# A change to a kernel

A Trainium2 kernel in raw Bass. Each change is traced through the code before it is run; then its result is given, and at the end why.

## The inputs

From the reference program:

~~~python
kernel_name = 'mk_xattn_ffn_d4_seqx_r8_a59b2f'
~~~

The reference program's inputs, by name, type and shape:

~~~text
x: float32 [32, 128, 128]
ctx_1024: float32 [32, 128, 128]
L0_xattn_Wg: float32 [128, 8]
L0_xattn_bg: float32 [8]
L0_xattn_W1: float32 [8, 128, 512]
L0_xattn_b1: float32 [8, 512]
L0_xattn_W2: float32 [8, 512, 128]
L0_xattn_b2: float32 [8, 128]
L0_ffn_centroids: float32 [8, 128]
L0_ffn_routing_bias: float32 [8]
L0_ffn_Wfc_r: float32 [8, 512, 128]
L0_ffn_Wproj_r: float32 [8, 128, 512]
L0_ffn_Wfc_sh: float32 [2, 512, 128]
L0_ffn_Wproj_sh: float32 [2, 128, 512]
L1_xattn_Wq: float32 [128, 128]
L1_xattn_bq: float32 [128]
L1_xattn_Wk: float32 [128, 128]
L1_xattn_bk: float32 [128]
L1_xattn_Wv: float32 [128, 128]
L1_xattn_bv: float32 [128]
L1_xattn_Wo: float32 [128, 128]
L1_xattn_bo: float32 [128]
L1_ffn_gate_w: float32 [8, 128]
L1_ffn_fc1_w: float32 [8, 512, 128]
L1_ffn_fc1_b: float32 [8, 1, 512]
L1_ffn_fc2_w: float32 [8, 512, 128]
L1_ffn_fc2_b: float32 [8, 1, 128]
L2_xattn_w_concat: float32 [128, 128]
L2_ffn_weight: float32 [128, 128]
L2_ffn_bias: float32 [128]
L3_xattn_Wq: float32 [16, 128, 8]
L3_xattn_Wk: float32 [16, 128, 8]
L3_xattn_Wv: float32 [16, 128, 8]
L3_xattn_Wo: float32 [128, 128]
L3_ffn_router_w: float32 [32, 128]
L3_ffn_router_bias: float32 [32]
L3_ffn_gate_w: float32 [32, 128, 128]
L3_ffn_up_w: float32 [32, 128, 128]
L3_ffn_down_w: float32 [32, 128, 128]
L3_ffn_sgate_w: float32 [512, 128]
L3_ffn_sup_w: float32 [512, 128]
L3_ffn_sdown_w: float32 [128, 512]
~~~

## The kernel

This version passes the check below. Parts that the changes do not touch are left out, as marked.

~~~python
from contextlib import ExitStack
import numpy as np
import concourse.bass as bass
from concourse import mybir
F32 = mybir.dt.float32
F32R = mybir.dt.float32r
BF16 = mybir.dt.bfloat16
F16 = mybir.dt.float16
FP8 = mybir.dt.float8e4
U32 = mybir.dt.uint32
I32 = mybir.dt.int32
ALU = mybir.AluOpType
ACT = mybir.ActivationFunctionType
AX = mybir.AxisListType
D = 128
TILES = 32
N = TILES * D
CH = 512
CHUNKS = N // CH
# ... lines 20 to 27 left out
GROUPS = HEADS // 4
# ... lines 29 to 36 left out
        self.sem, self.base, self.per, self.slots = sem, base, per, slots
        self.credit = per * slots
    def done(self, i):
        return i * self.per + (self.base + self.per * (1 + self.slots))
# ... lines 41 to 44 left out
        self.sem, self.count = sem, 0
# ... lines 46 to 53 left out
    def sb(self, name, shape, dt=F32, ctx=None):
        return (ctx or self.ctx).enter_context(self.nc.sbuf_tensor(name, shape, dt))
    def ps(self, name, ctx, shape=(128, CH), dt=F32):
        return ctx.enter_context(self.nc.psum_tensor(name, list(shape), dt))
    def counter(self, name, items, per=1, slots=2):
        if name not in self.counters:
            made = sum(n not in SOFTWARE for n in (*self.counters, *self.idle))
            if name not in self.idle and (name in SOFTWARE or made < SEMAPHORES):
                self.idle[name] = [self.ctx.enter_context(self.nc.semaphore(f"s_{name}")), 0]
            old = name if name in self.idle else next(n for n in self.idle if n not in SOFTWARE)
            self.counters[name] = self.idle.pop(old)
        sem, base = self.counters[name]
        self.counters[name][1] += (items + slots) * per
        return Counter(sem, base, per, slots)
# ... lines 68 to 74 left out
def cols(i, n=CH):
    return bass.ds(i * n, n)
# ... lines 77 to 85 left out
        stage = k.sb("ctx_stage", [128, 2, CH], F32, here)
# ... lines 87 to 94 left out
        kept = k.counter("kept", CHUNKS)
# ... lines 96 to 198 left out
        psa = [k.ps(f"{name}_psa{u}", here) for u in range(2)]
        psb = [k.ps(f"{name}_psb{u}", here) for u in range(2)]
# ... lines 201 to 213 left out
        turned = k.counter("turned", CHUNKS * turns, slots=4)
# ... lines 215 to 218 left out
        kept = k.counter("kept", CHUNKS * bool(router or quant))
# ... lines 220 to 445 left out
DW = D + PAY
# ... lines 447 to 450 left out
LAST_TILES = 96
# ... lines 452 to 454 left out
CUT = 63
# ... lines 456 to 461 left out
def route_phase(k, name, E, top, logits, rule, blocks, size=CH, bias=None, cap=None):
# ... lines 463 to 468 left out
    with ExitStack() as here:
# ... lines 470 to 478 left out
        before = k.sb(f"{name}_before", [128, 128], BF16, here)
# ... lines 480 to 506 left out
        shifted = k.counter("shifted", curves)
        curved = k.counter("curved", curves)
# ... lines 509 to 562 left out
        def _(pe):
# ... lines 564 to 567 left out
            for b in range(banks):
                lo, hi = b * per, min(E, b * per + per)
# ... lines 570 to 708 left out
def moe_phase(k, name, kind, E, top, blocks, w_dram, bias=None, shared=0, fixed=0):
    nc = k.nc
    FT = 4
    WC = 2 * FT * D
    UP = FT * D
    HB = 2 * CH
    B = 256
    TPB = B // D
# ... lines 717 to 721 left out
    ROWS_IN = 6
    OUT = 4
    with ExitStack() as here:
        raw = k.sb(f"{name}_raw", [128, RAW, WC], F32, here)
        xr = k.select[:, :2 * ROWS_IN * TPB * DW].bitcast(F32).rearrange("p (s t d) -> p s t d", s=ROWS_IN, d=DW)
        xt = k.sb(f"{name}_xt", [128, 2, B], F32, here)
        hf = k.sb(f"{name}_hf", [128, 2, HB], F32, here)
        yr = k.sb(f"{name}_yr", [128, OUT, TPB, D], F32, here)
# ... lines 730 to 734 left out
        pst = k.ps(f"{name}_pst", here)
        if shared:
# ... lines 737 to 745 left out
            first = k.counter("first_product", 2 * steps)
            acted = k.counter("acted", 2 * steps)
            hsplit = k.counter("h_split", 2 * steps)
            second = k.counter("second_product", steps)
# ... lines 750 to 755 left out
        x_in = [k.counter(f"x_in{v}", -(-(blocks - v) // ROWS_IN), 16, slots=0) for v in range(ROWS_IN)]
        y_out = [k.counter(f"y_out{v}", -(-(blocks - v) // OUT), 16 * TPB, slots=0) for v in range(OUT)]
        placed = k.counter("rows_placed", blocks, slots=0)
        link = k.chain("dve_steps")
        turned = k.counter("x_turned", blocks, slots=0)
        kept = k.counter("x_kept", blocks, slots=0)
# ... lines 762 to 821 left out
        def _(pe):
# ... lines 823 to 862 left out
            def turn(b):
# ... lines 864 to 868 left out
                last.then_inc(turned.sem, 1)
# ... lines 870 to 904 left out
        def _(act):
            def shared_curve(t):
                for p in range(2):
                    act.wait_ge(first.sem, first.done(2 * t + p))
                    act.wait_ge(hsplit.sem, hsplit.free(2 * t + p))
                    act.wait_ge(second.sem, second.free(t))
# ... lines 911 to 915 left out
            if shared:
                act.nop().then_inc(acted.sem, acted.credit)
                for n in range(shared):
                    act.wait_ge(s_in.sem, s_in.done(n))
                    act.activation(wh[:, n], raw[:, n], ACT.Copy).then_inc(high.sem, 1)
# ... lines 921 to 938 left out
        def _(dve):
# ... lines 940 to 945 left out
            def evacuate(o):
                dve.wait_ge(second.sem, second.done((o + 1) * shared - 1))
# ... lines 948 to 969 left out
            def keep_x(b):
                dve.wait_ge(turned.sem, turned.done(b))
                if b >= 2:
                    dve.wait_ge(b_first.sem, b_first.done(2 * (b - 2) + 1))
                dve.tensor_copy(xt[:, b % 2], pst[:, :B]).then_inc(kept.sem, 1)
            def place(b):
                row = xr[:, b % ROWS_IN]
                mine = slice(b * TPB, b * TPB + TPB)
                dve.wait_ge(x_in[b % ROWS_IN].sem, x_in[b % ROWS_IN].done(b // ROWS_IN))
# ... lines 979 to 983 left out
            def keep_rows(b):
                v = load_of(b) % RAW
                dve.wait_ge(b_second.sem, b_second.done(b))
                if b >= OUT:
                    dve.wait_ge(y_out[b % OUT].sem, y_out[b % OUT].done(b // OUT - 1))
# ... lines 989 to 992 left out
                else:
                    dve.tensor_copy(yr[:, b % OUT], src).then_inc(b_out.sem, 1)
# ... lines 995 to 1002 left out
def gated_phase(k, name, E, top, w_dram, shared, choice, out):
    nc = k.nc
    WC = 3 * D
    UP = 2 * D
    HALF = TILES // 2
    NT = LAST_TILES
    NP = NT // 2
    steps = CHUNKS * shared
    STEP = 5
    LOAD = 8
    AHEAD = 2
    XIN, YOUT, GOT = 6, 4, 4 * TPC
    HROWS = HALF * top
    with ExitStack() as here:
        wres = k.arena[:, :E * WC]
# ... lines 1018 to 1021 left out
        hl = k.sb(f"{name}_hl", [128, 4, CH], F32R, here)
        ys = k.sb(f"{name}_ys", [128, 2, CH], F32, here)
        kept_rows = k.sb(f"{name}_kept", [128, Choice.WORDS], F32, here)
        raw = k.sb(f"{name}_raw", [128, WC], F32, here)
# ... lines 1026 to 1035 stand in the diff
        last_norm = choice.last
# ... lines 1037 to 1045 stand in the diff
        xhigh = k.counter("columns_high", CHUNKS, slots=0)
        xsplit = k.counter("columns_split", CHUNKS, slots=0)
        whigh = k.counter("shared_high", shared, slots=0)
        wlow = k.counter("shared_low", shared, slots=0)
        first = k.counter("first_product", steps)
# ... lines 1051 to 1054 left out
        second = k.counter("second_product", steps, slots=4)
        evac = k.counter("y_evacuated", CHUNKS)
        zturned = k.counter("y_turned", CHUNKS)
# ... lines 1058 to 1080 stand in the diff
            c, m = divmod(g, TPC * top)
            j, t = divmod(m, TPC)
            return c * TPC + t, j
        @block.sync
        def _(sp):
            def fetch(q):
                if q % NP == 0:
# ... lines 1088 to 1094 stand in the diff
                fetch(q)
            for q in range(2 * NP):
                if q + XIN < 2 * NP:
                    fetch(q + XIN)
                if 20 <= q < 20 + 5 * shared and q % 5 == 0:
                    n = (q - 20) // 5
# ... lines 1101 to 1107 stand in the diff
                sp.wait_ge(finished.sem, finished.done(c))
                sp.dma_start(out[:, cols(c)], k.X[:, cols(c)]).then_inc(stored.sem, 16)
            sp.wait_ge(stored.sem, stored.done(CHUNKS - 1))
        @block.gpsimd
        def _(pool):
            for m in range(HROWS):
# ... lines 1114 to 1120 stand in the diff
            pool.wait_ge(last_norm.turned.sem, last_norm.turned.done(CHUNKS - 1))
            for h in range(2):
                for v in range(YOUT):
                    pool.wait_ge(y_out[v].sem, y_out[v].done(((h + 1) * NP - 1 - v) // YOUT))
                for g in range(h * HALF * top, (h + 1) * HALF * top):
# ... lines 1126 to 1128 left out
                    pool.indirect_dma_start(got[g % GOT], None, k.out_rows[:(h + 1) * NT * D],
                                            bass.IndirectOffsetOnAxis(ap=k.sent_to[:, j, i:i + 1], axis=0)) \
                        .then_inc(gathered[g % GOT // 2].sem, 16)
        @block.tensor
        def _(pe):
            for s in (first, second, zturned):
                pe.nop().then_inc(s.sem, s.credit)
            def up(t):
# ... lines 1137 to 1144 left out
                done.then_inc(first.sem, 1)
            def down(t):
# ... lines 1147 to 1151 left out
                mm3(pe, psy[o % 2], wh[:, n, w], wl[:, n, w], hh[:, t % 4], hl[:, t % 4],
                    start=n == 0, stop=n == shared - 1).then_inc(second.sem, 1)
            def turn_back(o):
                pe.wait_ge(evac.sem, evac.done(o))
                pe.wait_ge(zout.sem, zout.free(o))
                for i in range(TPC):
                    done = pe.transpose(psz[:, D * i:D * i + D], ys[:, o % 2, D * i:D * i + D], k.ident[:])
                done.then_inc(zturned.sem, 1)
            def shared_steps(lo, hi):
                for t in range(lo, lo + AHEAD):
                    up(t)
                for t in range(lo, hi):
                    if t + AHEAD < hi:
                        up(t + AHEAD)
                    if t > lo and t % shared == 0:
                        turn_back(t // shared - 1)
                    down(t)
                turn_back(hi // shared - 1)
            expert = {}
            def expert_places(n):
                _, found = nc.values_load_multi_w_load_instructions(
# ... lines 1173 to 1206 stand in the diff
                    last_norm.turn(pe, c, psn)
                if (c := chunk_at(n, 40)) is not None:
                    choice.router_product(pe, c, psn)
                if (c := chunk_at(n, 42)) is not None:
                    pe.wait_ge(choice.logits_kept.sem, choice.logits_kept.done(c))
                    choice.rank(pe, c, psn)
                if n == 73:
                    pe.wait_ge(choice.ranks_taken.sem, choice.ranks_taken.done(CHUNKS - 1))
                    choice.spread_table(pe, 1, psn)
# ... lines 1216 to 1227 stand in the diff
            for s in (gated, hhigh):
                act.nop().then_inc(s.sem, s.credit)
            def split_columns(c):
                act.activation(k.xn[:, 0, cols(c)], k.columns[:, 1, cols(c)], ACT.Copy).then_inc(xhigh.sem, 1)
            def curve(t):
                act.wait_ge(first.sem, first.done(t))
                act.wait_ge(hidden.sem, hidden.free(t))
                act.activation(gate[:, t % 2], psu[t % 2][:, :CH], ACT.Silu).then_inc(gated.sem, 1)
            def high(t):
                act.wait_ge(hidden.sem, hidden.done(t))
                act.wait_ge(second.sem, second.free(t))
                act.activation(hh[:, t % 4], hf[:, t % 2], ACT.Copy).then_inc(hhigh.sem, 1)
            def shared_steps(lo, hi):
                for t in range(lo, lo + AHEAD):
                    curve(t)
                    if t == lo:
                        high(t)
                for t in range(lo, hi):
                    if t + AHEAD < hi:
# ... lines 1247 to 1279 stand in the diff
            def choose_early(n):
                if (c := chunk_at(n, 40)) is not None:
                    choice.keep_columns(act, c, psn)
                if (c := chunk_at(n, 37)) is not None:
                    last_norm.inverse_root(act, c)
# ... lines 1285 to 1292 stand in the diff
            for s in (hidden, hsplit, evac, zout):
                dve.nop().then_inc(s.sem, s.credit)
            def split_columns(c):
                dve.wait_ge(xhigh.sem, xhigh.done(c))
                dve.tensor_tensor(k.xn[:, 1, cols(c)], k.columns[:, 1, cols(c)], k.xn[:, 0, cols(c)].bitcast(F32), ALU.subtract) \
                    .then_inc(xsplit.sem, 1)
            def weigh():
                gates = k.gates[:, :top]
                dve.wait_ge(exped.sem, exped.done(0))
                link(dve, dve.tensor_reduce(red[:], gates.rearrange("p j t -> p t j"), AX.X, ALU.add))
                link(dve, dve.tensor_scalar(red[:], red[:], 1e-12, None, ALU.max))
                link(dve, dve.reciprocal(red[:], red[:]))
                link(dve, dve.tensor_tensor(gates, gates, red[:].unsqueeze(1).to_broadcast([128, top, TILES]), ALU.mult))
            def split_weights(n):
                dve.wait_ge(whigh.sem, whigh.done(n))
                dve.tensor_tensor(wl[:, n], raw[:], wh[:, n].bitcast(F32), ALU.subtract).then_inc(wlow.sem, 1)
            def choose(n, slot):
                if slot == 0 and n - 34 < TILES:
                    last_norm.statistics(dve, (n - 34) // TPC, (n - 34) % TPC, 1)
                choice.choose(dve, n, slot, psn)
# ... lines 1313 to 1320 left out
            def evacuate(o):
                dve.wait_ge(second.sem, second.done((o + 1) * shared - 1))
# ... lines 1323 to 1338 left out
            def shared_steps(lo, hi, rows=None):
# ... lines 1340 to 1343 left out
                for t in range(lo, hi):
# ... lines 1345 to 1353 left out
                    if rows is not None and t >= rows:
                        for m in range(2 * (t - rows), 2 * (t - rows) + 2):
                            add_row(HROWS + m)
                evacuate(hi // shared - 1)
                add_shared(hi // shared - 1)
            def add_row(g):
                i, j = place_of(g)
                c = i // TPC
                dve.wait_ge(gathered[g % GOT // 2].sem, gathered[g % GOT // 2].done(g // GOT))
                if j > 0:
                    dve.wait_ge(weighed.sem, weighed.done(g - TPC))
                if c in sharing:
                    dve.wait_ge(zout.sem, zout.done(c))
                add = dve.scalar_tensor_tensor(k.X[:, cols(i, D)], got[g % GOT], k.gates[:, j, i:i + 1],
                                               k.X[:, cols(i, D)], ALU.mult, ALU.add)
                add.then_inc(weighed.sem, 1)
# ... lines 1370 to 1401 stand in the diff
            for g in range(HROWS + 2 * (steps - 3), 2 * HROWS):
                add_row(g)
def attention_phase(k, name, kind, w_q=None, w_k=None, w_v=None, w_o=None, b_q=None, b_k=None, b_v=None, b_o=None,
# ... lines 1405 to 1412 left out
    with ExitStack() as here:
# ... lines 1414 to 1439 left out
        pst = [] if stable else [k.ps(f"{name}_pst{g}", here) for g in range(2)]
        pso = [k.ps(f"{name}_pso{u}", here) for u in range(2)]
        psm = k.ps(f"{name}_psm", here)
        psr = k.ps(f"{name}_psr", here)
# ... lines 1444 to 1461 left out
        curve = k.counter("curve", GROUPS * TILES)
        shift = k.counter("shift", (GROUPS - stable) * TILES)
        fronted = k.counter("own_shift", TILES, slots=0) if stable else None
        exped = k.counter("exped", GROUPS * TILES)
# ... lines 1466 to 1622 left out
        def _(pe):
# ... lines 1624 to 1687 left out
            def turn(i, j):
                pe.wait_ge(onorm.sem, onorm.done(batch(i, j)))
                pe.transpose(psr[:, :D], ost[:, j % 2], k.ident[:]).then_inc(oturned.sem, 1)
            def out(i, j):
                pe.wait_ge(otaken.sem, otaken.done(batch(i, j)))
                pe.matmul(psr[:, D:2 * D], ot[:, j % 2], wo[:], start=True, stop=True,
                                    skip_group_check=True).then_inc(oproj.sem, 1)
# ... lines 1695 to 1774 left out
        def _(dve):
# ... lines 1776 to 1786 left out
            def chunk_piece(i, u, q):
# ... lines 1788 to 1813 left out
                if q == 0:
                    dve.wait_ge(mov_out.sem, mov_out.free(c))
                    hi, lo, ready = mov[:, 0], mov[:, 1], mov_ready
                else:
                    dve.wait_ge(stat_out.sem, stat_out.free(c))
                    hi, lo, ready = flat[:, 0], flat[:, 1], stat_ready
# ... lines 1820 to 1839 left out
            def back(i, j, g):
# ... lines 1841 to 1885 left out
    def __init__(self, k, name, ctx, xhat, tiles=TILES, by_act=False, kept=None):
# ... lines 1887 to 1903 left out
        self.turned = k.counter(f"{name}_turned", CHUNKS, slots=0)
# ... lines 1905 to 1975 left out
        self.turned = k.counter("nd_turned", CHUNKS, slots=0)
# ... lines 1977 to 2000 left out
def chunk_at(n, shift):
    if (n - shift) % TPC == 0 and 0 <= (n - shift) // TPC < CHUNKS:
        return (n - shift) // TPC
    return None
# ... lines 2005 to 2010 left out
class Choice:
# ... lines 2012 to 2015 left out
        kept = Kept(k.kept)
# ... lines 2017 to 2025 left out
        self.ones, self.ahead = (kept.take(D // 2).bitcast(BF16) for _ in range(2))
# ... lines 2027 to 2052 left out
        self.last = LastNorm(k, self.shift, self.rows, self.sent, earlier)
# ... lines 2054 to 2058 left out
        self.shifted = k.counter("shifted", CHUNKS, slots=0)
# ... lines 2060 to 2079 left out
        k, last = self.k, self.last
# ... lines 2081 to 2098 left out
    def rank(self, pe, c, psn):
# ... lines 2100 to 2102 left out
        for mask, at in ((self.ahead, 0), (self.ones, D)):
            for j in range(TOP):
                done = pe.matmul(psn[:, at:at + D], mask, self.picks[c % 2][:, j], start=j == 0, stop=j == TOP - 1,
                                 skip_group_check=True)
# ... lines 2107 to 2117 left out
    def choose(self, dve, n, slot, psn):
        k, E, link, last, by_tile, every_tile = self.k, self.E, self.link, self.last, self.by_tile, self.every_tile
# ... lines 2120 to 2182 left out
        for first, shift, slots in ((0, 44, (3, 4)), (2, 46, (2, 3))):
# ... lines 2184 to 2203 left out
def stream_phase(k, name, wo_first, ctx_tok, quant, w_q, w_k, w_v, wo_second, router, w_experts):
# ... lines 2205 to 2216 left out
    with ExitStack() as here:
        ring = k.sb(f"{name}_ring", [128, SLOTS, GROUPS, 4, 2 * D], F32R, here)
        k.kept = k.sb("kept", [128, Choice.WORDS], F32, here)
        choice = Choice(k)
# ... lines 2221 to 2249 left out
        psr = k.ps(f"{name}_psr", here)
        psn = k.ps(f"{name}_psn", here)
        before = ChunkNorm(k, "na", None, xh4, kept=choice.norm_area)
        middle = ChunkNorm(k, "nb", here, xh5, by_act=True)
        after = ChunkNorm(k, "nc", here, xh6)
# ... lines 2255 to 2276 left out
        product = k.counter("quant_product", CHUNKS, slots=0)
# ... lines 2278 to 2305 left out
        last = choice.last
# ... lines 2307 to 2419 left out
        def _(pool):
# ... lines 2421 to 2472 left out
            def item(n):
# ... lines 2474 to 2498 left out
                if (c := chunk_at(n, 7)) is not None:
                    pool.wait_ge(eighth.sem, eighth.done(c))
                    if c >= 1:
                        pool.wait_ge(product.sem, product.done(c - 1))
# ... lines 2503 to 2511 left out
            def choose(n):
                if (c := chunk_at(n, 38)) is not None:
                    last.normalise(pool, c)
                for m in range((n - SENT_FROM) * PER_ITEM, (n + 1 - SENT_FROM) * PER_ITEM):
                    if 0 <= m < SENDS:
                        choice.send(pool, m)
# ... lines 2518 to 2524 left out
        def _(pe):
# ... lines 2526 to 2533 left out
            def turn_norm(norm, kind, c):
                norm_bank()
                norm.turn(pe, c, psn)
                held.append((kind, c))
            def quant_product(c):
                norm_bank()
                pe.wait_ge(half_x.sem, half_x.done(c))
                for t in range(TPC):
                    last = pe.matmul(psn[:, D * t:D * t + D], x16[:, D * t:D * t + D], wq[:], start=True, stop=True,
                                     skip_group_check=True)
                last.then_inc(product.sem, 1)
                held.append(("quant", c))
            def choose(n):
                if n == 57:
                    norm_bank()
                    choice.spread_table(pe, 0, psn)
                    held.append(("table", 0))
                if (c := chunk_at(n, 39)) is not None and n < CUT:
                    turn_norm(last, "last", c)
                if (c := chunk_at(n, 40)) is not None:
                    norm_bank()
                    choice.router_product(pe, c, psn)
                    held.append(("logits", c))
                if (c := chunk_at(n, 42)) is not None:
                    norm_bank()
                    choice.rank(pe, c, psn)
                    held.append(("ranks", c))
# ... lines 2561 to 2596 left out
            def shifted(n, g):
# ... lines 2598 to 2630 left out
            def turn(n):
                pe.wait_ge(onorm.sem, onorm.done(n))
                pe.transpose(psr[:, :D], ost[:, n % 2], k.ident[:]).then_inc(oturned.sem, 1)
            def out(n):
                pe.wait_ge(otaken.sem, otaken.done(n))
                pe.matmul(psr[:, D:2 * D], ot[:, n % 2], wo[:, n // TILES], start=True, stop=True,
                          skip_group_check=True).then_inc(oproj.sem, 1)
# ... lines 2638 to 2641 left out
            def item(n):
                more, behind = n + 1 < ITEMS, n > 0
                if more:
                    scores(n + 1, 0)
                    scores(n + 1, 1)
                if behind:
# ... lines 2648 to 2655 stand in the diff
                if more:
                    scores(n + 1, 2)
                shifted(n, 1)
                if behind:
# ... lines 2660 to 2665 stand in the diff
                    turn(n - 1)
                if (c := chunk_at(n, 7)) is not None:
                    turn_norm(middle, "middle", c)
                shifted(n, 3)
                if behind:
                    out(n - 1)
                if (c := chunk_at(n, 13)) is not None:
                    turn_norm(after, "after", c)
                if (c := chunk_at(n, 8)) is not None:
                    quant_product(c)
                choose(n)
# ... lines 2677 to 2696 left out
        def _(act):
            nc.scalar.preload_act_table_set("natural_log_exp_and_others")
            def choose_early(n):
                if (c := chunk_at(n, 40)) is not None:
                    act.wait_ge(stat_out[c % 2].sem, stat_out[c % 2].done((CHUNKS + c) // 2))
                    choice.keep_columns(act, c, psn[:])
                if (c := chunk_at(n, 37)) is not None:
                    last.inverse_root(act, c)
            def choose_late(n):
                if (c := chunk_at(n, 38)) is not None:
                    if c == 0:
                        act.wait_ge(added_rows.sem, added_rows.done(4 * (CHUNKS - 2) - 1))
                        act.wait_ge(before.turned.sem, before.turned.done(CHUNKS - 1))
                        act.wait_ge(product.sem, product.done(CHUNKS - 1))
                        act.wait_ge(ffn_added.sem, ffn_added.done(CHUNKS - 1))
                    last.scale(act, c)
            def own_rows(s):
                act.activation(ring[ROWS:, slot_of(s)].rearrange("p g h q -> p (g h) q"), spread(own[ROWS:], 2 * D),
                               ACT.Copy).then_inc(owned.sem, 1)
            def high(norm, done, c, free=None):
                act.wait_ge(norm.turned.sem, norm.turned.done(c))
                if free is not None:
                    act.wait_ge(free.sem, free.done(c // 2))
                act.activation(k.xn[:, 0, cols(c)], psn[:], ACT.Copy).then_inc(done.sem, 1)
            def chunk_piece(n):
# ... lines 2722 to 2726 left out
                if q == TURN:
                    act.wait_ge(padded.sem, padded.done(2 * (BPC * (C - 2) + BPC - 1) + 1))
                    act.activation(vx[:, C % 2].rearrange("p b d -> p (b d)"), psm[:], ACT.Copy).then_inc(piece_out.sem, 1)
# ... lines 2730 to 2735 left out
                act.activation(tmp[:, int(q == VALUES)], psm[:], ACT.Copy).then_inc(piece_out.sem, 1)
# ... lines 2737 to 2742 left out
            def curve(n, g):
                act.wait_ge(fit.sem, fit.done(GROUPS * n + g))
                if n >= 2:
                    act.wait_ge(values.sem, values.done(n - 2))
                act.activation(prob[:, n % 2, g], psx[g % 2][:], ACT.Exp, scale=scale).then_inc(probs.sem, 1)
            def take_raw(n):
# ... lines 2749 to 2751 left out
                act.activation(oraw[:, n % 2], pso[:, 2 * D * (n % 2):2 * D * (n % 2) + 2 * D], ACT.Copy) \
                    .then_inc(rawtaken.sem, 1)
            def take(n):
# ... lines 2755 to 2757 left out
                act.activation(ot[:, n % 2], psr[:, :D], ACT.Copy).then_inc(otaken.sem, 1)
            def item(n):
                more, behind = n + 1 < ITEMS, n > 0
                if behind:
# ... lines 2762 to 2771 stand in the diff
                    after.inverse_root(act, c)
                choose_early(n)
                if behind:
                    take(n - 1)
                curve(n, 3)
# ... lines 2777 to 2783 left out
                if (c := chunk_at(n, 8)) is not None:
                    act.wait_ge(product.sem, product.done(c))
                    if c >= 1:
                        act.wait_ge(ffn_added.sem, ffn_added.done(c - 1))
                    act.activation(o16, psn[:], ACT.Copy).then_inc(rounded.sem, 1)
# ... lines 2789 to 2808 left out
        def _(dve):
            def choose(n, slot):
                if slot == 0 and 0 <= n - 34 < TILES:
                    dve.wait_ge(xadded.sem, xadded.done(n - 2))
                    last.statistics(dve, (n - 34) // TPC, (n - 34) % TPC, 1)
                if n == 41 and slot == 1:
                    dve.wait_ge(choice.router_in.sem, choice.router_in.done(1))
                    dve.wait_ge(choice.ready.sem, choice.ready.done(0))
                    dve.wait_ge(half_x.sem, half_x.done(CHUNKS - 1))
                    dve.wait_ge(eighth.sem, eighth.done(CHUNKS - 1))
                    dve.wait_ge(middle.turned.sem, middle.turned.done(CHUNKS - 1))
                    dve.wait_ge(added_rows.sem, added_rows.done(4 * (CHUNKS - 2) - 1))
                if n == 42 and slot == 0:
                    dve.wait_ge(after.turned.sem, after.turned.done(CHUNKS - 1))
                choice.choose(dve, n, slot, psn)
# ... lines 2824 to 2848 left out
            def add(n):
                x = k.X[:, cols(n % TILES, D)]
                dve.wait_ge(oproj.sem, oproj.done(n))
                dve.tensor_tensor(x, x, psr[:, D:2 * D], ALU.add).then_inc(xadded.sem, 1)
# ... lines 2853 to 2866 left out
            def aside(n, slot):
                choose(n, slot)
                if slot == 0 and 0 <= n - 2 < TILES:
                    dve.wait_ge(xadded.sem, xadded.done(n - 2))
                    middle.statistics(dve, (n - 2) // TPC, (n - 2) % TPC, 1)
                if slot == 1:
                    if (c := chunk_at(n, 14)) is not None:
                        low(after, high6, low6, c)
                    if (c := chunk_at(n, 9)) is not None:
                        dve.wait_ge(rounded.sem, rounded.done(c))
                        dve.wait_ge(biased.sem, biased.done(c))
                        dve.tensor_tensor(k.X[:, cols(c)], k.X[:, cols(c)], o16, ALU.add).then_inc(ffn_added.sem, 1)
                    if (c := chunk_at(n, 10)) is not None:
                        after.statistics(dve, c, 2, 2)
                if slot == 2:
                    if (c := chunk_at(n, -8)) is not None and c >= 2:
                        dve.wait_ge(added_rows.sem, added_rows.done(4 * (c - 2) + 3))
                        before.statistics(dve, c, 2, 2)
                    if (c := chunk_at(n, 9)) is not None:
                        dve.wait_ge(ffn_added.sem, ffn_added.done(c))
                        after.statistics(dve, c, 0, 2)
                    if (c := chunk_at(n, -9)) is not None and c >= 3:
                        dve.wait_ge(added_rows.sem, added_rows.done(4 * (c - 2) + 1))
                        before.statistics(dve, c, 0, 2)
                if slot == 3 and (c := chunk_at(n, -6)) is not None and c >= 2:
                    low(before, high4, low4, c)
                if slot == 3 and (c := chunk_at(n, 7)) is not None:
                    dve.wait_ge(middle.turned.sem, middle.turned.done(c))
                    if c >= 1:
                        dve.wait_ge(half_x.sem, half_x.done(c - 1))
                    dve.tensor_copy(x8, psn[:], saturate=False).then_inc(eighth.sem, 1)
# ... lines 2898 to 2941 left out
def network(nc, a, out):
    with ExitStack() as ctx:
# ... lines 2944 to 2950 left out
        k.ident = k.sb("ident", [D, D])
        k.sent_to = k.sb("sent_to", [128, TOP, TILES], U32)
        k.gates = k.sb("gates", [128, TOP, TILES])
# ... lines 2954 to 3003 left out
        choice = stream_phase(k, "a2", a["L2x_Wo"], a["ctx_tok"], (a["L2f_wT"], a["L2f_b"]),
# ... lines 3005 to 3007 left out
def _lay_out(v):
# ... lines 3009 to 3011 left out
    def first(w):
        return w.transpose(1, 0, 2)
    def second(w):
# ... lines 3015 to 3061 left out
~~~

## The check

Each version is built for the chip and then run in the instruction-level simulator with its race detector on. The run must end, and the outputs must be finite and agree with the reference within bounds. A version can fail by a data race, a semaphore race, a deadlock, NaN or inf, wrong values, a read of memory that it has not written, or a refusal by the build. The simulator fills memory that was never written with NaN and refuses most reads of bytes that still belong to an earlier tile.

## Change 1, to the kernel above

~~~diff
--- before.py
+++ after.py
@@ -1026,10 +1026,9 @@
         gate = k.sb(f"{name}_gate", [128, 2, CH], F32, here)
         hf = k.sb(f"{name}_hf", [128, 2, CH], F32, here)
         xr = k.sb(f"{name}_xr", [128, XIN, 2, D], F32, here)
-        xt = k.sb(f"{name}_xt", [128, 2, D], F32, here)
-        curved = k.sb(f"{name}_curved", [128, 2, D], F32, here)
-        hrow = k.sb(f"{name}_hrow", [128, 3, D], F32, here)
-        ht = k.sb(f"{name}_ht", [128, 2, D], F32, here)
+        xt = k.sb(f"{name}_xt", [128, 2, UP], F32, here)
+        curved = k.sb(f"{name}_curved", [128, 2, UP], F32, here)
+        ht = k.sb(f"{name}_ht", [128, 2, UP], F32, here)
         yr = k.sb(f"{name}_yr", [128, YOUT, 2, D], F32, here)
         red = k.sb(f"{name}_red", [128, TILES], F32, here)
         got = [choice.rows[v // TPC][:, v % TPC] for v in range(GOT)]
@@ -1037,9 +1036,9 @@
         psa = [k.ps(f"{name}_psa{u}", here, (128, 2 * CH)) for u in range(2)]
         psb = [k.ps(f"{name}_psb{u}", here, (128, 2 * CH)) for u in range(2)]
         psu, psy, psz = psa, [b[:, :CH] for b in psb], psb[0][:, CH:]
-        pst, psr = psb[0][:, :D], [b[:, CH:CH + D] for b in psb]
+        pst, psr = psb[0][:, :UP], [b[:, CH:CH + UP] for b in psb]
         psn = psb[1][:, :CH]
-        psg, psh = [a[:, :UP] for a in psa], [a[:, CH:CH + D] for a in psa]
+        psg = [a[:, :CH] for a in psa]
         link = k.chain("dve_steps")
         exped = k.counter("curved", 1, slots=0)
         w_in = k.counter("shared_in", shared, 16, slots=0)
@@ -1058,23 +1057,21 @@
         zout = k.counter("y_kept", CHUNKS, slots=1)
         x_in = [k.counter(f"x_in{v}", 2 * NP // XIN, 16, slots=0) for v in range(XIN)]
         y_out = [k.counter(f"tile_out{v}", 2 * NP // YOUT, 16, slots=0) for v in range(YOUT)]
-        turned = k.counter("x_turned", 2 * NT, slots=0)
-        kept = k.counter("x_kept", 2 * NT, slots=0)
-        product = k.counter("tile_first", 2 * NT, slots=0)
-        silu = k.counter("tile_curved", 2 * NT, slots=0)
-        rows_done = k.counter("tile_hidden", 2 * NT, slots=0)
-        hturned = k.counter("tile_turned", 2 * NT, slots=0)
-        hkept = k.counter("tile_kept", 2 * NT, slots=0)
-        last = k.counter("tile_second", 2 * NT, slots=0)
-        ykept = k.counter("tile_rows", 2 * NT, slots=0)
+        turned = k.counter("x_turned", 2 * NP, slots=0)
+        kept = k.counter("x_kept", 2 * NP, slots=0)
+        product = k.counter("pair_first", 2 * NP, slots=0)
+        silu = k.counter("pair_curved", 2 * NP, slots=0)
+        rows_done = k.counter("pair_hidden", 2 * NP, slots=0)
+        last = k.counter("pair_second", 2 * NP, slots=0)
+        ykept = k.counter("pair_rows", 2 * NP, slots=0)
         gathered = [k.counter(f"rows_back{v}", 2 * HALF * top // GOT, 32, slots=0) for v in range(GOT // 2)]
         weighed = k.counter("row_weighed", 2 * HALF * top, slots=0)
         finished = k.counter("chunk_finished", CHUNKS, slots=0)
         stored = k.counter("chunk_stored", CHUNKS, 16, slots=0)
         block = here.enter_context(nc.Block())
-        def tile_steps(lo, hi, one):
-            for s in range(lo - 4, hi):
-                for stage, ahead in (("turn", 4), ("first", 3), ("back", 1), ("second", 0)):
+        def pair_steps(lo, hi, one):
+            for s in range(lo - 3, hi):
+                for stage, ahead in (("turn", 3), ("first", 2), ("second", 0)):
                     if lo <= s + ahead < hi:
                         one(s + ahead, stage)
         def place_of(g):
@@ -1088,7 +1085,7 @@
                     for place in range(4):
                         sp.wait_ge(choice.sent[place].sem, choice.sent[place].done((q // NP + 1) * TPC * top - 1))
                 if q >= XIN:
-                    sp.wait_ge(turned.sem, turned.done(2 * (q - XIN) + 1))
+                    sp.wait_ge(turned.sem, turned.done(q - XIN))
                 sp.dma_start(xr[:, q % XIN], k.last_rows[q * UP:(q + 1) * UP].rearrange("(t p) d -> p t d", p=D)) \
                     .then_inc(x_in[q % XIN].sem, 16)
             for q in range(XIN):
@@ -1101,7 +1098,7 @@
                     if n > 0:
                         sp.wait_ge(wlow.sem, wlow.done(n - 1))
                     sp.dma_start(raw[:], w_dram[:, (E + n) * WC:(E + n + 1) * WC]).then_inc(w_in.sem, 16)
-                sp.wait_ge(ykept.sem, ykept.done(2 * q + 1))
+                sp.wait_ge(ykept.sem, ykept.done(q))
                 sp.dma_start(k.out_rows[q * UP:(q + 1) * UP].rearrange("(t p) d -> p t d", p=D), yr[:, q % YOUT]) \
                     .then_inc(y_out[q % YOUT].sem, 16)
             for c in range(CHUNKS):
@@ -1114,7 +1111,7 @@
                 if m == 8:
                     last_norm.normalise(pool, CHUNKS - 1)
                 if m >= 8:
-                    pool.wait_ge(kept.sem, kept.done((m - 8) * 3 // 2))
+                    pool.wait_ge(kept.sem, kept.done((m - 8) * 3 // 4))
                 choice.send(pool, HROWS + m)
             for place in range(4):
                 pool.wait_ge(choice.sent[place].sem, choice.sent[place].done(2 * TPC * top - 1))
@@ -1173,34 +1170,39 @@
                     k.expert_of[0:1, n:n + LOAD], engines=[mybir.EngineType.PE], min_val=0, max_val=(E - 1) * WC,
                     skip_runtime_bounds_check_because="VectorE counts experts from zero and takes the minimum with E - 1")
                 expert.update(zip(range(n, n + LOAD), found))
-            def one(n, stage):
+            def one(p, stage):
+                tiles = (2 * p, 2 * p + 1)
                 if stage == "turn":
-                    if n % 2 == 0:
-                        pe.wait_ge(x_in[n // 2 % XIN].sem, x_in[n // 2 % XIN].done(n // 2 // XIN))
-                    if n >= 1:
-                        pe.wait_ge(kept.sem, kept.done(n - 1))
-                    pe.transpose(pst, xr[:, n // 2 % XIN, n % 2], k.ident[:]).then_inc(turned.sem, 1)
+                    pe.wait_ge(x_in[p % XIN].sem, x_in[p % XIN].done(p // XIN))
+                    if p >= 1:
+                        pe.wait_ge(kept.sem, kept.done(p - 1))
+                    for u in range(2):
+                        done = pe.transpose(pst[:, cols(u, D)], xr[:, p % XIN, u], k.ident[:])
+                    done.then_inc(turned.sem, 1)
                 elif stage == "first":
-                    pe.wait_ge(kept.sem, kept.done(n))
-                    if n >= 2:
-                        pe.wait_ge(rows_done.sem, rows_done.done(n - 2))
-                    pe.matmul(psg[n % 2], xt[:, n % 2], wres[:, bass.ds(expert[n], UP)], start=True, stop=True) \
-                        .then_inc(product.sem, 1)
-                    if (n + 1) % LOAD == 0 and (n + 1) % NT:
-                        expert_places(n + 1)
-                elif stage == "back":
-                    pe.wait_ge(rows_done.sem, rows_done.done(n))
-                    if n >= 2:
-                        pe.wait_ge(hkept.sem, hkept.done(n - 2))
-                    pe.transpose(psh[n % 2], hrow[:, n % 3], k.ident[:]).then_inc(hturned.sem, 1)
+                    pe.wait_ge(kept.sem, kept.done(p))
+                    if p >= 2:
+                        pe.wait_ge(rows_done.sem, rows_done.done(p - 2))
+                    for u, n in enumerate(tiles):
+                        for f in range(2):
+                            done = pe.matmul(psg[p % 2][:, f * UP + u * D:f * UP + u * D + D],
+                                             wres[:, f * D:][:, bass.ds(expert[n], D)], xt[:, p % 2, cols(u, D)],
+                                             start=True, stop=True, skip_group_check=True)
+                    done.then_inc(product.sem, 1)
+                    if (tiles[1] + 1) % LOAD == 0 and (tiles[1] + 1) % NT:
+                        expert_places(tiles[1] + 1)
                 else:
-                    pe.wait_ge(hkept.sem, hkept.done(n))
-                    if n >= 2:
-                        pe.wait_ge(ykept.sem, ykept.done(n - 2))
-                    pe.matmul(psr[n % 2], ht[:, n % 2], wres[:, UP:][:, bass.ds(expert.pop(n), D)],
-                              start=True, stop=True).then_inc(last.sem, 1)
-                    if n < NT and n % STEP == STEP - 1:
-                        choose(CUT + 1 + n // STEP)
+                    pe.wait_ge(rows_done.sem, rows_done.done(p))
+                    if p >= 2:
+                        pe.wait_ge(ykept.sem, ykept.done(p - 2))
+                    for u, n in enumerate(tiles):
+                        done = pe.matmul(psr[p % 2][:, cols(u, D)], ht[:, p % 2, cols(u, D)],
+                                         wres[:, UP:][:, bass.ds(expert.pop(n), D)], start=True, stop=True,
+                                         skip_group_check=True)
+                    done.then_inc(last.sem, 1)
+                    for n in tiles:
+                        if n < NT and n % STEP == STEP - 1:
+                            choose(CUT + 1 + n // STEP)
             def choose(n):
                 if (c := chunk_at(n, 39)) is not None:
                     pe.wait_ge(choice.ranks_taken.sem, choice.ranks_taken.done(c - 1))
@@ -1216,12 +1218,12 @@
             choose(CUT)
             pe.wait_ge(k.res_in.sem, k.res_in.done(1))
             expert_places(0)
-            tile_steps(0, NT, one)
+            pair_steps(0, NP, one)
             pe.wait_ge(choice.known.sem, choice.known.done(1))
             expert_places(NT)
-            tile_steps(NT, 2 * NT, one)
-            for s in (kept, rows_done, hkept, ykept):
-                pe.wait_ge(s.sem, s.done(2 * NT - 1))
+            pair_steps(NP, 2 * NP, one)
+            for s in (kept, rows_done, ykept):
+                pe.wait_ge(s.sem, s.done(2 * NP - 1))
             shared_steps(0, steps)
         @block.scalar
         def _(act):
@@ -1247,33 +1249,37 @@
                         curve(t + AHEAD)
                     if t + 1 < hi:
                         high(t + 1)
-            def one(n, stage):
+            def one(p, stage):
                 if stage == "turn":
-                    act.wait_ge(turned.sem, turned.done(n))
-                    if n >= 2:
-                        act.wait_ge(product.sem, product.done(n - 2))
-                    act.activation(xt[:, n % 2], pst, ACT.Copy).then_inc(kept.sem, 1)
+                    act.wait_ge(turned.sem, turned.done(p))
+                    if p >= 2:
+                        act.wait_ge(product.sem, product.done(p - 2))
+                    act.activation(xt[:, p % 2], pst, ACT.Copy).then_inc(kept.sem, 1)
                 elif stage == "first":
-                    act.wait_ge(product.sem, product.done(n))
-                    if n >= 2:
-                        act.wait_ge(rows_done.sem, rows_done.done(n - 2))
-                    act.activation(curved[:, n % 2], psg[n % 2][:, :D], ACT.Silu).then_inc(silu.sem, 1)
-                elif stage == "second":
-                    act.wait_ge(last.sem, last.done(n))
-                    if n // 2 >= YOUT and n % 2 == 0:
-                        act.wait_ge(y_out[n // 2 % YOUT].sem, y_out[n // 2 % YOUT].done(n // 2 // YOUT - 1))
-                    act.activation(yr[:, n // 2 % YOUT, n % 2], psr[n % 2], ACT.Copy).then_inc(ykept.sem, 1)
-                    if n < NT and n % STEP == 1:
-                        choose_early(CUT + 1 + n // STEP)
-                    if n < NT and n % STEP == 3:
-                        choose_late(CUT + 1 + n // STEP)
-                    if 56 <= n < 56 + 10 * shared and n % 10 == 6:
-                        split_weights((n - 56) // 10)
-                    if n == NT - 2:
-                        act.wait_ge(choice.shifted.sem, choice.shifted.done(CHUNKS - 1))
-                        act.activation(k.gates[:, :top], k.gates[:, :top], ACT.Exp).then_inc(exped.sem, 1)
-                    if n >= NT and n % 12 == 6:
-                        split_columns((n - NT) // 12)
+                    act.wait_ge(product.sem, product.done(p))
+                    if p >= 2:
+                        act.wait_ge(rows_done.sem, rows_done.done(p - 2))
+                    act.activation(curved[:, p % 2], psg[p % 2][:, :UP], ACT.Silu).then_inc(silu.sem, 1)
+                else:
+                    act.wait_ge(last.sem, last.done(p))
+                    if p >= YOUT:
+                        act.wait_ge(y_out[p % YOUT].sem, y_out[p % YOUT].done(p // YOUT - 1))
+                    act.activation(yr[:, p % YOUT].rearrange("p t d -> p (t d)"), psr[p % 2], ACT.Copy) \
+                        .then_inc(ykept.sem, 1)
+                    for n in (2 * p, 2 * p + 1):
+                        aside(n)
+            def aside(n):
+                if n < NT and n % STEP == 1:
+                    choose_early(CUT + 1 + n // STEP)
+                if n < NT and n % STEP == 3:
+                    choose_late(CUT + 1 + n // STEP)
+                if 56 <= n < 56 + 10 * shared and n % 10 == 6:
+                    split_weights((n - 56) // 10)
+                if n == NT - 2:
+                    act.wait_ge(choice.shifted.sem, choice.shifted.done(CHUNKS - 1))
+                    act.activation(k.gates[:, :top], k.gates[:, :top], ACT.Exp).then_inc(exped.sem, 1)
+                if n >= NT and n % 12 == 6:
+                    split_columns((n - NT) // 12)
             def split_weights(n):
                 act.wait_ge(w_in.sem, w_in.done(n))
                 act.activation(wh[:, n], raw[:], ACT.Copy).then_inc(whigh.sem, 1)
@@ -1285,8 +1291,8 @@
             def choose_late(n):
                 if (c := chunk_at(n, 38)) is not None:
                     last_norm.scale(act, c)
-            tile_steps(0, NT, one)
-            tile_steps(NT, 2 * NT, one)
+            pair_steps(0, NP, one)
+            pair_steps(NP, 2 * NP, one)
             shared_steps(0, steps)
         @block.vector
         def _(dve):
@@ -1370,32 +1376,30 @@
                 added.append(g)
                 if c in sharing and g % (TPC * top) == TPC * top - 1:
                     finish(c)
-            def one(n, stage):
-                if stage == "back":
-                    dve.wait_ge(hturned.sem, hturned.done(n))
-                    if n >= 2:
-                        dve.wait_ge(last.sem, last.done(n - 2))
-                    dve.tensor_copy(ht[:, n % 2], psh[n % 2]).then_inc(hkept.sem, 1)
-                elif stage == "first":
-                    dve.wait_ge(silu.sem, silu.done(n))
-                    if n >= 3:
-                        dve.wait_ge(hturned.sem, hturned.done(n - 3))
-                    dve.tensor_tensor(hrow[:, n % 3], curved[:, n % 2], psg[n % 2][:, D:], ALU.mult) \
+            def one(p, stage):
+                if stage == "first":
+                    dve.wait_ge(silu.sem, silu.done(p))
+                    if p >= 2:
+                        dve.wait_ge(last.sem, last.done(p - 2))
+                    dve.tensor_tensor(ht[:, p % 2], curved[:, p % 2], psg[p % 2][:, UP:], ALU.mult) \
                         .then_inc(rows_done.sem, 1)
                 elif stage == "second":
-                    if n < NT and n % STEP < 4:
-                        choose(CUT + 1 + n // STEP, n % STEP)
-                    if 56 <= n < 56 + 10 * shared and n % 10 == 8:
-                        split_weights((n - 56) // 10)
-                    if n == NT:
-                        weigh()
-                    if n >= NT and n % 12 == 6:
-                        split_columns((n - NT) // 12)
-                    if n >= NT + 8:
-                        for g in range((n - NT - 8) * 2 // 3, (n - NT - 7) * 2 // 3):
-                            add_row(g)
-            tile_steps(0, NT, one)
-            tile_steps(NT, 2 * NT, one)
+                    for n in (2 * p, 2 * p + 1):
+                        aside(n)
+            def aside(n):
+                if n < NT and n % STEP < 4:
+                    choose(CUT + 1 + n // STEP, n % STEP)
+                if 56 <= n < 56 + 10 * shared and n % 10 == 8:
+                    split_weights((n - 56) // 10)
+                if n == NT:
+                    weigh()
+                if n >= NT and n % 12 == 6:
+                    split_columns((n - NT) // 12)
+                if n >= NT + 8:
+                    for g in range((n - NT - 8) * 2 // 3, (n - NT - 7) * 2 // 3):
+                        add_row(g)
+            pair_steps(0, NP, one)
+            pair_steps(NP, 2 * NP, one)
             for g in range((NT - 8) * 2 // 3, HROWS):
                 add_row(g)
             shared_steps(0, steps, rows=3)
@@ -2648,8 +2652,6 @@
                     times_v(n - 1, 1)
                 if n == FILL_AT:
                     fill()
-                if (c := chunk_at(n, -6)) is not None and c >= 2:
-                    turn_norm(before, "before", c)
                 pe.wait_ge(max_kept.sem, max_kept.done(n))
                 chunk_piece(n)
                 shifted(n, 0)
@@ -2660,6 +2662,8 @@
                     turn_raw(n - 1)
                 if more:
                     scores(n + 1, 3)
+                if (c := chunk_at(n, -6)) is not None and c >= 2:
+                    turn_norm(before, "before", c)
                 shifted(n, 2)
                 times_v(n, 0)
                 if behind:
@@ -2762,10 +2766,10 @@
                     take_raw(n - 1)
                 chunk_piece(n)
                 curve(n, 0)
+                curve(n, 1)
+                curve(n, 2)
                 if (c := chunk_at(n, -6)) is not None and c >= 2:
                     high(before, high4, c)
-                curve(n, 1)
-                curve(n, 2)
                 if (c := chunk_at(n, 5)) is not None:
                     middle.inverse_root(act, c)
                 if (c := chunk_at(n, 10)) is not None:
~~~

### Trace

1. The diff, in order.
 - Buffers: `xt`, `curved` and `ht` become `[128, 2, UP]`, and `hrow` goes. `pst` and `psr` become UP wide, `psg` becomes one bank `a[:, :CH]`, and `psh` goes.
 - Counters: `turned`, `kept`, `product`, `silu`, `rows_done`, `last` and `ykept` count 2*NP pairs. `hturned` and `hkept` go.
 - `tile_steps` (aheads 4, 3, 1, 0) becomes `pair_steps` (aheads 3, 2, 0).
 - SP: the waits on `turned` and `ykept` become per pair.
 - Pool: the pacing wait becomes `(m - 8) * 3 // 4`.
 - PE: `one` does two transposes, four first products and two second products per pair. `choose` comes after both tiles.
 - ACT and DVE: per-pair `one`, with side work moved to `aside(n)` for both tiles.
 - `stream_phase`: PE `turn_norm(before)` moves to before `shifted(n, 2)`, and ACT `high(before)` moves to after `curve(n, 2)`.

2. Shapes and values. A matmul gives `lhsT.T @ rhs`. The stationary operand is now the weight slice `wres[:, f * D:][:, bass.ds(expert[n], D)]` and the moving one is `xt` (features by tokens), so the output is hidden by tokens. For u=0,1 and f=0 it lands in columns 0..127 and 128..255; for f=1, in 256..383 and 384..511. Silu reads `[:, :UP]` (gates of both tiles) and DVE multiplies by `[:, UP:]`. The result `ht` is hidden by tokens, and the second product uses it as stationary operand, giving tokens by D in `yr` layout. Values are right without the transpose back. The largest expert offset (E-1)*WC plus D+D stays inside E*WC.

3. PSUM. `psg` is 512 fp32, exactly one bank. `pst` is in the first bank of `psb[0]`, `psr` in the second bank of each `psb`, and `psn` in the first bank of `psb[1]`. Does `start=True` on several matmuls in one bank lose data? The Trainium skill's PSUM page says the flag clears bits, not data, and no group here spans two matmuls. Each result is complete after one instruction, so this closes.

4. Reuse.
 - PE `turn` waits `kept.done(p - 1)` before rewriting `pst`.
 - ACT waits `product.done(p - 2)` before rewriting `xt[p % 2]`.
 - PE `first` waits `rows_done.done(p - 2)` before rewriting `psg`.
 - ACT `first` waits the same before rewriting `curved`.
 - DVE waits `last.done(p - 2)` before rewriting `ht`.
 - PE `second` waits `ykept.done(p - 2)` before rewriting `psr`.
 - ACT waits `y_out` of pair p-4 before rewriting `yr`.
 - Increments sit on the last matmul or transpose of a pair. The skill's TensorE page has matmuls completing in program order, so earlier ones are covered. No race is found.

5. Plain pipeline, step s. PE runs turn(s+3), first(s+2), second(s). ACT runs turn(s+3), first(s+2), second(s) and asides. DVE runs first(s+2), then asides of tiles 2s and 2s+1. First trips: s=-3 turns pair 0, s=-2 turns 1 and does first(0) up to s=0, where second(0) waits `rows_done.done(0)`, supplied at s=-2. No cycle arises among these three engines alone.

6. SP was not retimed: `fetch(q + XIN)` with XIN=6, then the shared weight load, then the `ykept` wait and the store. At q=20, n=0: no `wlow` wait, load issued. At q=25, n=1: `fetch(31)` goes out, then `sp.wait_ge(wlow.sem, wlow.done(n - 1))` waits for `wlow.done(0)`. `fetch(32)` belongs to q=26. Can `wlow` 0 arrive with only pairs 0..31 loaded?

7. The producer of `wlow` 0 is DVE `split_weights(0)`, in `aside(n)` where `n % 10 == 8`, so tile 58, pair 29, step s=29. Its input `whigh` 0 comes from ACT at tile 56, pair 28. That step needs the store of pair 24, which SP issued at q=24, so it is available.

8. Before DVE reaches the asides of step 29 it runs `one(31, "first")`, which waits `silu.done(31)`. ACT gives silu 31 in its own step 29, but its order there is `one(32, "turn")` first, which waits `turned.done(32)`. PE likewise runs `one(32, "turn")` before `one(31, "first")`, and that turn waits `x_in[2].done(5)`, the load of pair 32. That load is `fetch(32)`, behind SP's wait of step 6.

9. The circle: SP at q=25 waits for `wlow` 0; DVE waits for silu 31; ACT waits for turned 32; PE waits for x_in of pair 32; SP has not issued it. Could another path issue pair 32? The prologue issues `range(XIN)` only, and the loop issues one per q in SP program order, so none does. All increments in the circle come from these queues, so no schedule avoids it.

10. Check on the old code. DVE tile step 58 needed first(61) and ACT/PE turn(62). Tile 62 is in pair 31, already fetched at q=25. The old lookahead of 4 tiles from tile 58 ended at 62; the new lookahead of 3 pairs from pair 29 ends at pair 32, tiles 64 and 65. That one pair is past the fetch window, so the count disagreement is real.

11. Condition: n=1 exists only when `shared` is at least 2. The call giving `shared` is left out. The `n > 0` branch, the single `raw` reused under `wlow`, and `t % shared` with `start=n == 0, stop=n == shared - 1` are all written for several shared experts. With one shared expert this circle would not exist.

12. Remaining places. Pool pacing: index `(m - 8) * 3 // 4` stays at or below the old progress in pairs. In SBUF, three buffers grow by 1024 bytes each and `hrow` frees 1536, a net 1536 bytes; the total cannot be formed. In `stream_phase`, PE's `turn_norm(before)` now precedes `shifted(n, 2)` and ACT's `high` follows `curve(n, 2)`. ACT reaches `high` once fit 2 is given and the turn is already issued by then. DVE's `low` is in slot 3, after both. The `norm_bank` lines are left out, and nothing printed makes a circle.

13. Weighing: data layout, banks and slot reuse hold. The one fault found is the wait circle at pairs 25, 29, 31 and 32, certain on every schedule if `shared` is 2 or more. The forecast is a deadlock in the first half of the gated phase, before any output is complete.

Verdict before the run: it deadlocks (chance of passing: 9 in 100).

### Result

The version was refused by the build.

~~~text
AssertionError: a register-held lhsT / LDWEIGHTS address is not supported with float32 operands
  line 1129, in gated_phase: @block.tensor
  line 1221, in _: pair_steps(0, NP, one)
  line 1076, in pair_steps: one(s + ahead, stage)
  line 1188, in one: done = pe.matmul(psg[p % 2][:, f * UP + u * D:f * UP + u * D + D],
~~~

## Trying a fix

The message refuses a register-held `lhsT` address with float32 operands. Line 1188 is the `first` product, where change 1 made `wres[..., bass.ds(expert[n], D)]` the stationary operand; `expert[n]` sits in a register. The old product, and the `second` product still, hold `xt` or `ht` stationary at a fixed address and stream the weights. A repair must stream the expert's weights in both products. The first then gives tokens by hidden, so the hidden rows must be turned back before `second`; copying each expert's weights to a fixed place would need new register loads elsewhere. Rows can lie in `hf`, whose printed uses come later. The circle of steps 6 to 9 is also real for two shared experts, one load short: SP's weight load moves two pairs later.

~~~diff
--- before.py
+++ after.py
@@ -1039,5 +1039,5 @@
         pst, psr = psb[0][:, :UP], [b[:, CH:CH + UP] for b in psb]
         psn = psb[1][:, :CH]
-        psg = [a[:, :CH] for a in psa]
+        psg, psh = [a[:, :CH] for a in psa], [a[:, CH:CH + UP] for a in psa]
         link = k.chain("dve_steps")
         exped = k.counter("curved", 1, slots=0)
@@ -1063,4 +1063,6 @@
         silu = k.counter("pair_curved", 2 * NP, slots=0)
         rows_done = k.counter("pair_hidden", 2 * NP, slots=0)
+        hturned = k.counter("pair_turned", 2 * NP, slots=0)
+        hkept = k.counter("pair_kept", 2 * NP, slots=0)
         last = k.counter("pair_second", 2 * NP, slots=0)
         ykept = k.counter("pair_rows", 2 * NP, slots=0)
@@ -1072,5 +1074,5 @@
         def pair_steps(lo, hi, one):
             for s in range(lo - 3, hi):
-                for stage, ahead in (("turn", 3), ("first", 2), ("second", 0)):
+                for stage, ahead in (("turn", 3), ("first", 2), ("back", 1), ("second", 0)):
                     if lo <= s + ahead < hi:
                         one(s + ahead, stage)
@@ -1094,6 +1096,6 @@
                 if q + XIN < 2 * NP:
                     fetch(q + XIN)
-                if 20 <= q < 20 + 5 * shared and q % 5 == 0:
-                    n = (q - 20) // 5
+                if 22 <= q < 22 + 5 * shared and q % 5 == 2:
+                    n = (q - 22) // 5
                     if n > 0:
                         sp.wait_ge(wlow.sem, wlow.done(n - 1))
@@ -1187,11 +1189,18 @@
                         for f in range(2):
                             done = pe.matmul(psg[p % 2][:, f * UP + u * D:f * UP + u * D + D],
-                                             wres[:, f * D:][:, bass.ds(expert[n], D)], xt[:, p % 2, cols(u, D)],
+                                             xt[:, p % 2, cols(u, D)], wres[:, f * D:][:, bass.ds(expert[n], D)],
                                              start=True, stop=True, skip_group_check=True)
                     done.then_inc(product.sem, 1)
                     if (tiles[1] + 1) % LOAD == 0 and (tiles[1] + 1) % NT:
                         expert_places(tiles[1] + 1)
+                elif stage == "back":
+                    pe.wait_ge(rows_done.sem, rows_done.done(p))
+                    if p >= 2:
+                        pe.wait_ge(hkept.sem, hkept.done(p - 2))
+                    for u in range(2):
+                        done = pe.transpose(psh[p % 2][:, cols(u, D)], hf[:, p % 2, cols(u, D)], k.ident[:])
+                    done.then_inc(hturned.sem, 1)
                 else:
-                    pe.wait_ge(rows_done.sem, rows_done.done(p))
+                    pe.wait_ge(hkept.sem, hkept.done(p))
                     if p >= 2:
                         pe.wait_ge(ykept.sem, ykept.done(p - 2))
@@ -1223,5 +1232,5 @@
             expert_places(NT)
             pair_steps(NP, 2 * NP, one)
-            for s in (kept, rows_done, ykept):
+            for s in (kept, rows_done, hkept, ykept):
                 pe.wait_ge(s.sem, s.done(2 * NP - 1))
             shared_steps(0, steps)
@@ -1261,5 +1270,5 @@
                         act.wait_ge(rows_done.sem, rows_done.done(p - 2))
                     act.activation(curved[:, p % 2], psg[p % 2][:, :UP], ACT.Silu).then_inc(silu.sem, 1)
-                else:
+                elif stage == "second":
                     act.wait_ge(last.sem, last.done(p))
                     if p >= YOUT:
@@ -1381,7 +1390,12 @@
                     dve.wait_ge(silu.sem, silu.done(p))
                     if p >= 2:
+                        dve.wait_ge(hturned.sem, hturned.done(p - 2))
+                    dve.tensor_tensor(hf[:, p % 2, :UP], curved[:, p % 2], psg[p % 2][:, UP:], ALU.mult) \
+                        .then_inc(rows_done.sem, 1)
+                elif stage == "back":
+                    dve.wait_ge(hturned.sem, hturned.done(p))
+                    if p >= 2:
                         dve.wait_ge(last.sem, last.done(p - 2))
-                    dve.tensor_tensor(ht[:, p % 2], curved[:, p % 2], psg[p % 2][:, UP:], ALU.mult) \
-                        .then_inc(rows_done.sem, 1)
+                    dve.tensor_copy(ht[:, p % 2], psh[p % 2]).then_inc(hkept.sem, 1)
                 elif stage == "second":
                     for n in (2 * p, 2 * p + 1):
~~~

Both products now stream the register-held weights, as the passing kernel did, and `ht` again holds hidden by tokens. `psh` takes the free second banks of `psa`; `hf` adds no SBUF. At q = 22 + 5n SP has issued pair 28 + 5n, while `wlow` n - 1 needs pair 27 + 5n, so that circle opens. The risks are PE registers, up to fourteen expert values at once against twelve, and an order hidden in left-out lines of the routing side work. Passing is likelier than not. Chance of passing: 70 in 100.

The patched version passed the check.

The build accepts the patched version and its outputs agree in the simulator; it was not run on a chip. The patch cures the refused address but gives up the direct hidden-by-tokens product: the transpose back and the copy into `ht` return. Pairing stays. Moving SP's weight load was not tested alone. "A repair must stream the expert's weights in both products" and "would need new register loads elsewhere" are too strong: PE could stream the slice past `k.ident` into PSUM, and ACT or DVE could copy it from there to a fixed place in SBUF, where it could serve as `lhsT`. No run tried this.

## Why change 1 failed

The rule comes from the build's message: a matmul with float32 operands may not take its stationary operand from a register-held address. Before the change the register slice of `wres` was only ever streamed, in the third argument, while `xt` and `ht` stood at fixed addresses. That argument order protected the products. Turning the hidden rows back with a transpose was the price of it.

On a chip. The build refuses this version, so no program exists and nothing reaches a chip.

The trace in hindsight. Step 2 went wrong. It named the weight slice as the new stationary operand, then checked only the algebra, the columns and the offset bound. It took a register offset to be as acceptable for `lhsT` as for `rhs`. The printed code gave a hint: the old expert products put `bass.ds(expert...)` in the third argument, and `xt` and `ht` are `F32`. No step asked whether the new role is legal for that dtype. Step 13 therefore named the wait circle as the one fault and forecast a deadlock, while the build refuses the version before any wait can run.

Steps 6 to 10 recount correctly. With `shared` at least 2 the circle follows from the printed lines, but no run showed it. The patched version does not have it: its first `wlow` wait stands at q=27, after `fetch(32)` at q=26.

To carry over. When a change swaps the matmul operands, check which one has a register-held address: by this message, it cannot be the stationary one with float32 operands.
